# A change to a kernel

A Trainium2 kernel in raw Bass. Each change is traced through the code before it is run; then its result is given, and at the end why.

## The inputs

From the reference program:

~~~python
kernel_name = 'mk_early_fusion_d1_tok_img1024_r4_052d98'
~~~

The reference program's inputs, by name, type and shape:

~~~text
x: float32 [64, 3, 96, 96]
txt: float32 [64, 77, 256]
L0_tok_pixel_masks: float32 [4, 1, 168, 168]
L0_tok_conv_w: float32 [256, 3, 14, 14]
L0_tok_class_emb: float32 [256]
L0_tok_la_ln_q_g: float32 [256]
L0_tok_la_ln_q_b: float32 [256]
L0_tok_la_wq: float32 [256, 256]
L0_tok_la_ln_kv_g: float32 [256]
L0_tok_la_ln_kv_b: float32 [256]
L0_tok_la_wkv: float32 [256, 512]
L0_tok_la_proj_w: float32 [256, 256]
L0_tok_la_proj_b: float32 [256]
L0_tok_ga_ln_q_g: float32 [256]
L0_tok_ga_ln_q_b: float32 [256]
L0_tok_ga_wq: float32 [256, 256]
L0_tok_ga_ln_kv_g: float32 [256]
L0_tok_ga_ln_kv_b: float32 [256]
L0_tok_ga_wkv: float32 [256, 512]
L0_tok_ga_proj_w: float32 [256, 256]
L0_tok_ga_proj_b: float32 [256]
L0_tok_mod_w: float32 [256, 256]
L0_tok_mod_b: float32 [256]
L0_attn_ln_g: float32 [256]
L0_attn_ln_b: float32 [256]
L0_attn_w_qkv: float32 [256, 768]
L0_attn_b_qkv: float32 [768]
L0_attn_w_rel: float32 [16, 16]
L0_attn_w_out: float32 [256, 256]
L0_attn_b_out: float32 [256]
L0_ffn_expert_weights: float32 [2048, 2]
L0_ffn_expert_indices: int32 [2048, 2]
L0_ffn_w1_A: float32 [512, 256]
L0_ffn_w1_B: float32 [512, 1024]
L0_ffn_w2_A: float32 [512, 1024]
L0_ffn_w2_B: float32 [512, 256]
~~~

## The kernel

This version passes the check below. Parts that the changes do not touch are left out, as marked.

~~~python
from contextlib import ExitStack
import numpy as np
import concourse.bass as bass
from concourse import mybir
F32, I32 = mybir.dt.float32, mybir.dt.int32
ALU = mybir.AluOpType
ACT = mybir.ActivationFunctionType
X = mybir.AxisListType.X
NB, CIN, IMG = 64, 3, 96
C = 256
PS, CS, WIN = 14, 3, 2
NW = CS * CS
HW = WIN * WIN
TXT, T = 77, 82
H8, DH8 = 8, 32
NH, HD = 16, 16
HG, NT = 4, 4
GW = HG * T
NE, RANK, FF, TOPK = 8, 64, 1024, 2
NTOK = 2048
NTILE = 39
NSLOT = 48
EPS = 1e-5
PIX = CIN * PS * PS
PCH = 128
H_LOADS = ((0, 3), (3, 20), (20, 30), (30, 41))
class Semaphores:
    def __init__(self, nc, ctx):
        self.nc, self.ctx, self.made = nc, ctx, {}
    def __getitem__(self, name):
        if name not in self.made:
            self.made[name] = self.ctx.enter_context(self.nc.semaphore(name))
        return self.made[name]
def row(ap, parts):
    return ap.rearrange("(a n) -> a n", a=1).to_broadcast([parts, ap.shape[0]])
def tokenizer_block(nc, S, I, R, big, wqkv, cols, pout, cout, ident_all):
    NN = NTOK // 128 * TOPK
    HB = NB // 2
    GROUPS = ((0, 1), (1, 4), (4, 9), (9, 13), (13, 18))
# ... lines 40 to 57 left out
    with ExitStack() as ctx:
        def sb(name, shape, dt=F32):
            return ctx.enter_context(nc.sbuf_tensor(name, shape, dt))
        patches = big[0:PCH, 0:18 * 5 * 128].rearrange("p (n q t) -> p n q t", n=18, q=5)
        H = big[:, 0:NB * T // 128 * C].rearrange("p (n c) -> p n c", c=C)
# ... lines 63 to 83 left out
        PS8 = [ctx.enter_context(nc.psum_tensor(f"tk_ps{i}", [128, 512], F32)) for i in range(8)]
# ... lines 85 to 96 left out
        def gain(k, c):
            return cols[:, 4 * k + c:4 * k + c + 1]
        def shift(k):
            return cols[:, 4 * k + 2:4 * k + 4]
        def stat_of(item):
            kind, h, k = item
            return {"kv": 10 * h + 1 + k, "q": 10 * h, "lg": 20 + h, "gq": 22}[kind]
        block = ctx.enter_context(nc.Block())
        @block.sync
        def _(sp):
            sp.dma_start(ei[:].rearrange("p (n k) -> p n k", k=TOPK),
                         I["ff_expert_indices"].rearrange("(n p) k -> p n k", p=128)).then_inc(S["r_in"], 16)
            sp.dma_start(ew[:].rearrange("p (n k) -> p n k", k=TOPK),
                         I["ff_expert_weights"].rearrange("(n p) k -> p n k", p=128)).then_inc(S["r_in"], 16)
            sp.dma_start(steps[:], I["steps"]).then_inc(S["r_in"], 16)
# ... lines 112 to 148 left out
        def _(pool):
            pool.memset(mhalf[:], -0.5).then_inc(S["mhalf_set"], 1)
            pool.wait_ge(S["mhalf_set"], 1)
            def rstd(n):
                first, last = rs_order[n][0], rs_order[n][-1]
                a, b = stat_of(first), stat_of(last) + 1
                pool.wait_ge(S["mv_ready"], mv_count[last])
                pool.tensor_scalar(rs[:, a:b], mv[:, a:b, 1], EPS, 1.0, ALU.add, ALU.mult).then_inc(S["vareps"], 1)
                pool.wait_ge(S["vareps"], n + 1)
                pool.tensor_tensor(rs[:, a:b], rs[:, a:b], mhalf[:, 0:b - a], ALU.pow).then_inc(S["rs_ready"], 1)
            def add_patch(h, k):
                pool.wait_ge(S["pe_ready"], 9 * h + k + 1)
                if k > 1:
                    pool.wait_ge(S["red_sum"], 8 * h + k - 1)
                pool.tensor_tensor(red[:, h, :], pe[:, 0, :] if k == 1 else red[:, h, :], pe[:, k, :], ALU.add).then_inc(S["red_sum"], 1)
            def residual(h):
                pool.wait_ge(S["prw_in"], 16 * 7)
                pool.wait_ge(S["red_ready"], h + 1)
                pool.tensor_tensor(lout[:, h, :], red[:, h, :], pj_row[:], ALU.add).then_inc(S["res_row"], 1)
            def list_entries(lo, hi):
                for n in range(lo, hi):
                    pool.indirect_dma_start(out=slots, out_offset=bass.IndirectOffsetOnAxis(addri[:, n:n + 1], 0),
                                            in_=entry[:, n:n + 1], in_offset=None).then_inc(S["r_listed"], 16)
            rstd(0)
            for k in range(1, NW):
# ... lines 174 to 215 left out
            def shift_rows(k, w, cols_, dst):
                for c in range(2):
                    mm = te.matmul(dst, shiftb[:, k, c, :], w[:, c, cols_], start=(c == 0), stop=(c == 1))
                return mm
            def xnT(n):
                te.wait_ge(S["xn_ready"], n + 1)
                if n == 0:
                    te.wait_ge(S["ident_in"], 48)
                if n >= 2:
                    te.wait_ge(S["xT_ready"], n - 1)
                for c in range(2):
                    mm = te.transpose(PS8[2 + n % 2][:, c * 128:c * 128 + 128], xn[:, n % 2, c * 128:c * 128 + 128], ident_all[:])
                mm.then_inc(S["xT_ps"], 1)
# ... lines 229 to 255 left out
            def turn_agg(h):
                te.wait_ge(S["agg_ready"], h + 1)
                if h == 0:
                    te.wait_ge(S["shift_rows"], 4)
                else:
                    te.wait_ge(S["cout_ready"], 1)
                for c in range(2):
                    mm = te.transpose(PS8[4][:, c * 128:c * 128 + 128], agg[:, c * 128:c * 128 + 128], ident_all[:])
                mm.then_inc(S["tail_ps"], 1)
            def local_out(h):
                te.wait_ge(S["tail_act"], 4 * h + 1)
                te.wait_ge(S["prw_in"], 16 * 7)
                if h == 1:
                    te.wait_ge(S["tail_act"], 4)
                for c in range(2):
                    mm = te.matmul(PS8[5][:, 0:C], aggT[:, c, :], wpj[:, c, :], start=(c == 0), stop=(c == 1))
                mm.then_inc(S["tail_ps"], 1)
            def turn_lout(h):
                te.wait_ge(S["lout_ready"], h + 1)
                for c in range(2):
                    mm = te.transpose(PS8[4][:, c * 128:c * 128 + 128], lout[:, h, c * 128:c * 128 + 128], ident_all[:])
                mm.then_inc(S["tail_ps"], 1)
            def patch_out(h):
                te.wait_ge(S["tail_act"], 4 * h + 2)
                for c in range(2):
                    mm = te.matmul(PS8[5][:, 0:C], loutT[:, c, :], wmod[:, c, :], start=(c == 0), stop=(c == 1))
                mm.then_inc(S["tail_ps"], 1)
            def turn_weights(h):
                te.wait_ge(S["sg_ready"], h + 1)
                te.transpose(PS8[4][:, 0:H8], sg[:], ident_all[0:H8, 0:H8]).then_inc(S["tail_ps"], 1)
            def global_sum(h):
                te.wait_ge(S["prodg_ready"], h + 1)
                te.wait_ge(S["pout_ready"], h + 1)
                for c in range(2):
                    mm = te.matmul(PS8[5][:, c * HB:c * HB + HB], gv[:, c * 128:c * 128 + 128], sel[:], start=True, stop=True)
                mm.then_inc(S["tail_ps"], 1)
            def class_out(h):
                te.wait_ge(S["tail_act"], 4 * h + 4)
                for c in range(2):
                    mm = te.matmul(PS8[4][0:HB, 0:C], gaggT[:, c, :], gwpj[:, c, :], start=(c == 0), stop=(c == 1))
                mm.then_inc(S["tail_ps"], 1)
# ... lines 297 to 361 left out
            def copy_pe(n):
                act.wait_ge(S["conv_done"], n + 1)
                if n >= 9:
                    act.wait_ge(S["xn_ready"], place["kv", 0, n - 9] + 1)
                    act.wait_ge(S["red_sum"], 8)
                act.activation(pe[:, n % 9, :], PS8[n % 2][:, 0:C], ACT.Copy).then_inc(S["pe_ready"], 1)
            def copy_xT(n):
                act.wait_ge(S["xT_ps"], n + 1)
                if n >= 2:
                    act.wait_ge(S["proj_ps"], n - 1)
                act.activation(xT[:, n % 2, :, :], PS8[2 + n % 2][:, 0:256].rearrange("p (c t) -> p c t", c=2), ACT.Copy).then_inc(S["xT_ready"], 1)
            def copy_v(n):
                if items[n][0] != "kv":
                    return
                h, k = items[n][1:]
                act.wait_ge(S["proj_ps"], n + 1)
                if h == 1:
                    act.wait_ge(S["agg_ready"], 1)
                act.activation(kv[:, k, C:2 * C], PS8[n % 2][:, 0:C], ACT.Copy).then_inc(S["v_read"], 1)
            def exponent(h):
                act.wait_ge(S["sc_shifted"], h + 1)
                act.activation(sc[:], sc[:], ACT.Exp).then_inc(S["sc_exp"], 1)
            def copy_aggT(h):
                act.wait_ge(S["tail_ps"], 7 * h + 1)
                act.activation(aggT[:], PS8[4][:, 0:256].rearrange("p (c t) -> p c t", c=2), ACT.Copy).then_inc(S["tail_act"], 1)
            def copy_loutT(h):
                act.wait_ge(S["tail_ps"], 7 * h + 3)
                act.activation(loutT[:], PS8[4][:, 0:256].rearrange("p (c t) -> p c t", c=2), ACT.Copy).then_inc(S["tail_act"], 1)
            def global_exponent(h):
                act.wait_ge(S["sg_shifted"], h + 1)
                act.activation(sg[:], sg[:], ACT.Exp).then_inc(S["tail_act"], 1)
            def copy_gaggT(h):
                act.wait_ge(S["tail_ps"], 7 * h + 6)
                act.activation(gaggT[:], PS8[5][:, 0:2 * HB].rearrange("p (c b) -> p c b", c=2), ACT.Copy).then_inc(S["tail_act"], 1)
# ... lines 396 to 446 left out
        def _(v):
            def rchain(ins):
                rchain.n += 1
                ins.then_inc(S["r_step"], 1)
                v.wait_ge(S["r_step"], rchain.n)
# ... lines 452 to 459 left out
            for e in range(NE):
                ins = v.tensor_scalar(hit[:, e, :], ec[:], float(e), None, ALU.is_equal)
            ins.then_inc(S["r_hit"], 1)
            v.wait_ge(S["r_ps"], 1)
# ... lines 464 to 472 left out
            rchain(v.tensor_reduce(tef[:], past[:], X, ALU.add))
            rchain(v.tensor_scalar(tef[:], tef[:], float(NE - 1), None, ALU.min))
            rchain(v.tensor_copy(R["tile_expert"][:], tef[:]))
            rchain(v.tensor_tensor(base[:], tend[:], ntile[:], ALU.subtract))
            rchain(v.tensor_scalar(base[:], base[:], 128.0, None, ALU.mult))
            rchain(v.tensor_tensor(rank, upto, total, ALU.subtract))
            rchain(v.tensor_tensor(rank, rank, PS8[5][:, 0:NE * NN].rearrange("p (e n) -> p e n", e=NE), ALU.add))
# ... lines 480 to 483 left out
            rchain(v.tensor_copy(posi[:], pos[:]))
            v.tensor_scalar(ti[:], posi[:], 7, None, ALU.logical_shift_right)
            rchain(v.tensor_scalar(pi[:], posi[:], 127, None, ALU.bitwise_and))
            v.tensor_copy(tf[:], ti[:])
            rchain(v.tensor_copy(pf[:], pi[:]))
            rchain(v.scalar_tensor_tensor(out=addr[:], in0=pf[:], scalar=float(NSLOT), in1=tf[:], op0=ALU.mult, op1=ALU.add))
            v.tensor_copy(addri[:], addr[:]).then_inc(S["r_addr"], 1)
            def chain(ins):
                chain.n += 1
                ins.then_inc(S["tk_step"], 1)
                v.wait_ge(S["tk_step"], chain.n)
            chain.n = 0
            def statistics(item, src):
                k = stat_of(item)
                chain(v.bn_stats(stats[:, k, :], src))
                v.bn_aggr(mv[:, k, :], stats[:, k, :]).then_inc(S["mv_ready"], 1)
            def patch_stats(n):
                v.wait_ge(S["pe_ready"], n + 1)
                statistics(("kv", n // 9, n % 9), pe[:, n % 9, :])
            def mean_patch(h):
                v.wait_ge(S["red_sum"], 8 * h + 8)
                v.tensor_scalar(red[:, h, :], red[:, h, :], 1.0 / NW, None, ALU.mult).then_inc(S["red_ready"], 1)
                v.wait_ge(S["red_ready"], h + 1)
                statistics(("q", h, 0), red[:, h, :])
            def normalise(n):
                kind, h, k = items[n]
                src = {"kv": pe[:, k, :], "q": red[:, h, :], "gq": cls[:], "lg": lout[:, h, :]}[kind]
                m = stat_of(items[n])
                v.wait_ge(S["rs_ready"], rs_count[items[n]])
                if n >= 2:
                    v.wait_ge(S["xT_ps"], n - 1)
                v.tensor_scalar(xn[:, n % 2, :], src, mv[:, m, 0:1], rs[:, m:m + 1], ALU.subtract, ALU.mult).then_inc(S["xn_ready"], 1)
            def consume(n):
# ... lines 517 to 525 left out
                else:
                    if h == 1:
                        v.wait_ge(S["tail_ps"], 5)
                        v.wait_ge(S["tail_ps"], 6)
                    v.tensor_scalar(sg[:], bank[0:H8, C:C + 128], bs[:], None, ALU.add)
                    v.tensor_tensor(gv[:], bank[:, 0:C], gbv_row[:], ALU.add).then_inc(S["proj_read"], 1)
                v.wait_ge(S["proj_read"], n + 1)
            def dots(k):
                chain(v.tensor_tensor(kv[:, k, 0:C], kv[:, k, 0:C], qv[:], ALU.mult))
                chain(v.tensor_reduce(sc[:, k, :], kv[:, k, 0:C].rearrange("p (h d) -> p h d", h=H8), X, ALU.add))
            def softmax_shift():
                chain(v.tensor_scalar(sc[:], sc[:], float(C) ** -0.5, None, ALU.mult))
                chain(v.tensor_reduce(sx[:], sc[:].rearrange("p n h -> p h n"), X, ALU.max))
                v.tensor_tensor(sc[:], sc[:], sx[:].unsqueeze(1).to_broadcast([128, NW, H8]), ALU.subtract).then_inc(S["sc_shifted"], 1)
            def softmax_divide(h):
                v.wait_ge(S["sc_exp"], h + 1)
                chain(v.tensor_reduce(ssum[:], sc[:].rearrange("p n h -> p h n"), X, ALU.add))
                chain(v.reciprocal(rsum[:], ssum[:]))
                chain(v.tensor_tensor(sc[:], sc[:], rsum[:].unsqueeze(1).to_broadcast([128, NW, H8]), ALU.mult))
            def weigh(h):
                v.wait_ge(S["v_read"], NW * (h + 1))
                vals = kv[:, :, C:2 * C].rearrange("p n (h d) -> p n h d", h=H8)
                chain(v.tensor_tensor(vals, vals, sc[:].unsqueeze(3).to_broadcast([128, NW, H8, DH8]), ALU.mult))
            def window_sum(h):
                if h == 1:
                    v.wait_ge(S["tail_ps"], 1)
                vals = kv[:, :, C:2 * C]
                chain(v.tensor_tensor(vals[:, 0:4, :], vals[:, 0:4, :], vals[:, 4:8, :], ALU.add))
                chain(v.tensor_tensor(vals[:, 0:2, :], vals[:, 0:2, :], vals[:, 2:4, :], ALU.add))
                chain(v.tensor_tensor(vals[:, 0, :], vals[:, 0, :], vals[:, 1, :], ALU.add))
                chain(v.tensor_tensor(agg[:], vals[:, 0, :], vals[:, 8, :], ALU.add))
                v.tensor_tensor(agg[:], agg[:], bkv_row[:, C:2 * C], ALU.add).then_inc(S["agg_ready"], 1)
            def local_residual(h):
                v.wait_ge(S["tail_ps"], 7 * h + 2)
                v.wait_ge(S["res_row"], h + 1)
                v.tensor_tensor(lout[:, h, :], lout[:, h, :], PS8[5][:, 0:C], ALU.add).then_inc(S["lout_ready"], 1)
                v.wait_ge(S["lout_ready"], h + 1)
            def patch_row(h):
                v.wait_ge(S["tail_ps"], 7 * h + 4)
                v.tensor_tensor(pout[:, h, :], PS8[5][:, 0:C], mod_row[:], ALU.add).then_inc(S["pout_ready"], 1)
            def global_shift(h):
                s3 = sg[:].rearrange("p (w b) -> p w b", w=HW)
                chain(v.tensor_reduce(sgx[:], s3.rearrange("p w b -> p b w"), X, ALU.max))
                v.tensor_tensor(s3, s3, sgx[:].unsqueeze(1).to_broadcast([H8, HW, HB]), ALU.subtract).then_inc(S["sg_shifted"], 1)
            def global_divide(h):
                s3 = sg[:].rearrange("p (w b) -> p w b", w=HW)
                v.wait_ge(S["tail_act"], 4 * h + 3)
                chain(v.tensor_reduce(sgs[:], s3.rearrange("p w b -> p b w"), X, ALU.add))
                chain(v.reciprocal(sgr[:], sgs[:]))
                v.tensor_tensor(s3, s3, sgr[:].unsqueeze(1).to_broadcast([H8, HW, HB]), ALU.mult).then_inc(S["sg_ready"], 1)
            def global_weigh(h):
                v.wait_ge(S["tail_ps"], 7 * h + 5)
                g3 = gv[:].rearrange("p (h d) -> p h d", h=H8)
                v.tensor_tensor(g3, g3, PS8[4][:, 0:H8].unsqueeze(2).to_broadcast([128, H8, DH8]), ALU.mult).then_inc(S["prodg_ready"], 1)
            def class_row(h):
                v.wait_ge(S["tail_ps"], 7 * h + 7)
                v.tensor_tensor(cout[:, h, :], PS8[4][0:HB, 0:C], cls_row[:], ALU.add).then_inc(S["cout_ready"], 1)
# ... lines 583 to 631 left out
            normalise(12)
            chain(v.tensor_scalar(wgs0[:], wgs0[:], float(C) ** -0.5, None, ALU.mult))
            v.sem_inc(S["wgs_ready"], 1)
            for c in range(2):
                ins = v.tensor_scalar(wgs[:, c, :], wgs0[:, c, :], gain(3, c), None, ALU.mult)
            ins.then_inc(S["wgs_ready"], 1)
            mean_patch(1)
# ... lines 639 to 677 left out
            v.wait_ge(S["r_list_in"], 16)
            rchain(v.tensor_scalar(lst[:], R["slot_entry"][:], NTOK * TOPK - 1, None, ALU.min))
            rchain(v.tensor_scalar(R["slot_token"][:], lst[:], 1, None, ALU.logical_shift_right))
def attention_block(nc, S, I, A, W, H, ident_all, out):
    NTL = NB * T // 128
    NQ = NB // 4
    QT = 4 * T
    RH, RA, RV = 1024, 512, 3
# ... lines 686 to 688 left out
    def turned(b):
        return [n for n in range(NTL) if turn_at[n] == b]
    def projected(b):
        return [n for n in range(NTL) if last_of[n] == b - 3]
# ... lines 693 to 695 left out
    def valued(b):
        return [n for n in range(NTL) if first_of[n] == b + 1]
    def pieces(lo, size, ring):
        a = lo % ring
        first = min(size, ring - a)
        return [(a, 0, first)] + ([(0, first, size - first)] if first < size else [])
# ... lines 702 to 713 left out
    with ExitStack() as ctx:
        def sb(name, shape, dt=F32):
            return ctx.enter_context(nc.sbuf_tensor(name, shape, dt))
# ... lines 717 to 737 left out
        psS = ctx.enter_context(nc.psum_tensor("psS", [128, HG, 512], F32))
        psQ = ctx.enter_context(nc.psum_tensor("psQ", [128, 3, 512], F32))
        psO = ctx.enter_context(nc.psum_tensor("psO", [128, 512], F32))
        tokens = out.rearrange("b t c -> (b t) c")
        def bank(use):
            return psQ[:, place[use] % 3, :]
# ... lines 744 to 777 left out
            def prepare(n):
                pool.wait_ge(S["a_mv_ready"], n + 1)
                pool.tensor_scalar(rst[:, n % 4:n % 4 + 1], mv[:, n % 4, 1:2], 1.0 + EPS, EPS * EPS, ALU.mult, ALU.add).then_inc(S["a_var"], 1)
                pool.wait_ge(S["a_var"], n + 1)
                pool.tensor_tensor(rst[:, n % 4:n % 4 + 1], rst[:, n % 4:n % 4 + 1], mhalf[:], ALU.pow).then_inc(S["a_rst"], 1)
                pool.wait_ge(S["a_rst"], n + 1)
                if n >= 3:
                    pool.wait_ge(S["xT_done"], n - 2)
                pool.tensor_scalar(xh[:, n % 3, :], H[:, n, :], mv[:, n % 4, 0:1], rst[:, n % 4:n % 4 + 1],
                                   ALU.subtract, ALU.mult).then_inc(S["xh_ready"], 1)
            def add_row(n):
                pool.wait_ge(S["out_row_ready"], 1)
                pool.wait_ge(S["xh_ready"], n + 1)
                pool.tensor_tensor(H[:, n, :], H[:, n, :], out_row[:], ALU.add).then_inc(S["h_rowed"], 1)
            def add_project(n):
                pool.wait_ge(S["psQ_act"], by_act["project", n])
                pool.wait_ge(S["h_rowed"], n + 1)
                pool.tensor_tensor(H[:, n, :], H[:, n, :], po[:, n % 2, :], ALU.add).then_inc(S["res_ready"], 1)
# ... lines 796 to 814 left out
            def free(use):
                k = place[use]
                if k >= 3:
                    before = uses[k - 3]
                    if before[0] == "qk":
                        te.wait_ge(S["psQ_dve"], by_dve[before])
                    elif before[0] == "turn":
                        te.wait_ge(S["probT_ready"], before[1] + 1)
                    else:
                        te.wait_ge(S["psQ_act"], by_act[before])
            def xT(n):
                te.wait_ge(S["xh_ready"], n + 1)
                free(("xT", n))
                for c in range(2):
                    mm = te.transpose(bank(("xT", n))[:, 128 * c:128 * c + 128], xh[:, n % 3, 128 * c:128 * c + 128], ident_all[:])
                mm.then_inc(S["xT_done"], 1)
            def qk(q, j):
                te.wait_ge(S["psQ_act"], by_act["xT", tiles_of[q]])
                free(("qk", 4 * q + j))
                for a, lo, size in pieces(QT * q, QT, RH):
                    for c in range(2):
                        mm = te.matmul(bank(("qk", 4 * q + j))[:, lo:lo + size], wqkv[:, c, 128 * j:128 * j + 128], hT[:, c, a:a + size],
                                       start=(c == 0), stop=(c == 1))
                mm.then_inc(S["qk_done"], 1)
            def val(n):
                te.wait_ge(S["psQ_act"], by_act["xT", n])
                free(("val", n))
                a = 128 * n % RH
                for c in range(2):
                    mm = te.matmul(bank(("val", n))[:, 0:C], hT[:, c, a:a + 128], wv[:, c, :], start=(c == 0), stop=(c == 1))
                mm.then_inc(S["val_done"], 1)
            def scores(b):
                te.wait_ge(S["psQ_dve"], by_dve["qk", 4 * (b // 4) + 3])
                te.wait_ge(S["shifted"], 2 * b)
                par, cols = b // 4 % 2, slice(T * (b % 4), T * (b % 4) + T)
                for t in range(2):
                    for a in range(2):
                        s = (2 * t + a) * T
                        for g in range(HG):
                            rows = slice(32 * g, 32 * g + 32)
                            mm = te.matmul(psS[0:T, g, s:s + T], qT[rows, par, a, t, cols], kT[rows, par, a, t, cols],
                                           start=True, stop=True)
                mm.then_inc(S["scores_done"], 1)
            def turn(b, g):
                te.wait_ge(S["prob_ready"], 2 * b + g // 2 + 1)
                free(("turn", 4 * b + g))
                for s in range(4):
                    mm = te.transpose(bank(("turn", 4 * b + g))[0:T, s * T:s * T + T], prob[:, b % 2, g, s, :], ident_all[0:T, 0:T])
                mm.then_inc(S["turn_done"], 1)
            def weigh(b):
                te.wait_ge(S["probT_ready"], 4 * b + 4)
                te.wait_ge(S["v_in%d" % (b % 4)], 16 * v_pieces[b])
                if b == 0:
                    te.wait_ge(S["out_row_ready"], 1)
                te.wait_ge(S["attT_ready"], b)
                for h in range(NH):
                    k, s = h % 4, h // 4
                    mm = te.matmul(psO[32 * k:32 * k + 32, s * T:s * T + T], vv[:, b % 4, h, :],
                                   probT[:, b % 2, h % 8 // 2, 2 * (h // 8) + h % 2, :], start=True, stop=True, tile_position=(0, 32 * k))
                mm.then_inc(S["weigh_done"], 1)
            def turn_back(b):
                te.wait_ge(S["oT_ready"], b + 1)
                for s in range(4):
                    mm = te.transpose(psO[0:T, s * 128:s * 128 + 128], oT[:, s, :], ident_all[:])
                mm.then_inc(S["back_done"], 1)
            def turn_att(b):
                te.wait_ge(S["att_ready"], b + 1)
                for c in range(2):
                    mm = te.transpose(psO[:, c * T:c * T + T], att[:, 8 * c:8 * c + 8, :].rearrange("p h d -> p (h d)"), ident_all[0:T, 0:T])
                mm.then_inc(S["attT_ps"], 1)
            def project(n):
                te.wait_ge(S["attT_ready"], last_of[n] + 1)
                free(("project", n))
                a = 128 * n % RA
                for c in range(2):
                    mm = te.matmul(bank(("project", n))[:, 0:C], attT[:, c, a:a + 128], wout[:, c, :], start=(c == 0), stop=(c == 1))
                mm.then_inc(S["project_done"], 1)
# ... lines 892 to 926 left out
            def copy_xT(n):
                act.wait_ge(S["xT_done"], n + 1)
                gone, a = n - RH // 128, 128 * n % RH
                if gone >= 0:
                    act.wait_ge(S["val_done"], gone + 1)
                    act.wait_ge(S["qk_done"], 4 * ((128 * gone + 127) // QT + 1))
                act.activation(hT[:, :, a:a + 128], bank(("xT", n))[:, 0:256].rearrange("p (c t) -> p c t", c=2),
                               ACT.Copy).then_inc(S["psQ_act"], 1)
            def copy_val(n):
                act.wait_ge(S["val_done"], n + 1)
                if n >= RV:
                    for k in range(first_of[n - RV], last_of[n - RV] + 1):
                        act.wait_ge(S["v_in%d" % (k % 4)], 16 * v_pieces[k])
                act.activation(vs[:, n % RV, :, 0:HD], bank(("val", n))[:, 0:C].rearrange("p (h d) -> p h d", h=NH),
                               ACT.Copy).then_inc(S["psQ_act"], 1)
            def copy_oT(b):
                act.wait_ge(S["weigh_done"], b + 1)
                act.activation(oT[:].rearrange("p s t -> p (s t)"), psO[:, 0:4 * T], ACT.Copy).then_inc(S["oT_ready"], 1)
            def copy_attT(b):
                act.wait_ge(S["attT_ps"], b + 1)
                done = (T * b + T - RA + 127) // 128
                if done > 0:
                    act.wait_ge(S["project_done"], done)
                for a, lo, size in pieces(T * b, T, RA):
                    ins = act.activation(attT[:, :, a:a + size], psO[:, 0:2 * T].rearrange("p (c t) -> p c t", c=2)[:, :, lo:lo + size], ACT.Copy)
                ins.then_inc(S["attT_ready"], 1)
            def copy_project(n):
                act.wait_ge(S["project_done"], n + 1)
                if n >= 2:
                    act.wait_ge(S["res_ready"], n - 1)
                act.activation(po[:, n % 2, :], bank(("project", n))[:, 0:C], ACT.Copy).then_inc(S["psQ_act"], 1)
            def exponent(b, half):
                act.wait_ge(S["shifted"], 2 * b + half + 1)
                act.activation(prob[:, b % 2, 2 * half:2 * half + 2, :, :], prob[:, b % 2, 2 * half:2 * half + 2, :, :],
                               ACT.Exp).then_inc(S["prob_ready"], 1)
            def copy_probT(b, g):
                act.wait_ge(S["turn_done"], 4 * b + g + 1)
                if g == 0 and b >= 2:
                    act.wait_ge(S["weigh_done"], b - 1)
                act.activation(probT[:, b % 2, g, :, :].rearrange("p s t -> p (s t)"), bank(("turn", 4 * b + g))[0:T, 0:4 * T],
                               ACT.Copy).then_inc(S["probT_ready"], 1)
            for n in range(3):
                copy_xT(n)
            act.wait_ge(S["vv_ones"], 1)
            copy_val(0)
            for n in range(3, 6):
                copy_xT(n)
            for b in range(NB + 3):
                if 0 <= b - 2 < NB:
                    copy_oT(b - 2)
                if 0 <= b - 1 < NB:
                    copy_probT(b - 1, 0)
                for n in turned(b):
                    copy_xT(n)
                for n in valued(b):
                    copy_val(n)
                if 0 <= b - 1 < NB:
                    copy_probT(b - 1, 1)
                if b < NB:
                    exponent(b, 0)
                for n in projected(b):
                    copy_project(n)
                if 0 <= b - 1 < NB:
                    copy_probT(b - 1, 2)
                if b < NB:
                    exponent(b, 1)
                if 0 <= b - 1 < NB:
                    copy_probT(b - 1, 3)
                if 0 <= b - 2 < NB:
                    copy_attT(b - 2)
        @block.vector
        def _(v):
            def normal_stats(n):
                if n >= 4:
                    v.wait_ge(S["xh_ready"], n - 3)
                v.wait_ge(S["h_in%d" % sum(n >= lo for lo, _ in H_LOADS[1:])], 16)
                v.bn_stats(stats[:, n % 2, :], H[:, n, :]).then_inc(S["a_st"], 1)
                v.wait_ge(S["a_st"], n + 1)
                v.bn_aggr(mv[:, n % 4, :], stats[:, n % 2, :]).then_inc(S["a_mv_ready"], 1)
            def read_qk(q, j):
                v.wait_ge(S["qk_done"], 4 * q + j + 1)
                if q >= 2:
                    v.wait_ge(S["scores_done"], 4 * (q - 1))
                dst, scal, add, t = (qT, ownq, qadd, j) if j < 2 else (kT, own, kadd, j - 2)
                for a in range(2):
                    ins = v.scalar_tensor_tensor(out=dst[:, q % 2, a, t, :].rearrange("p (b t) -> p b t", b=4),
                                                 in0=bank(("qk", 4 * q + j))[:, 0:QT].rearrange("p (b t) -> p b t", b=4),
                                                 scalar=scal[:, a:a + 1], in1=add[:, a, t, :].unsqueeze(1).to_broadcast([128, 4, T]),
                                                 op0=ALU.mult, op1=ALU.add)
                ins.then_inc(S["psQ_dve"], 1)
            def shift(b, half):
                v.wait_ge(S["scores_done"], b + 1)
                if b >= 2:
                    v.wait_ge(S["turn_done"], 4 * (b - 1))
                s4 = psS[0:T, 2 * half:2 * half + 2, 0:4 * T].rearrange("p g (s t) -> p g s t", s=4)
                v.tensor_reduce(mx[:, half, :, :], s4, X, ALU.max).then_inc(S["max_ready"], 1)
                v.wait_ge(S["max_ready"], 2 * b + half + 1)
                v.tensor_tensor(prob[:, b % 2, 2 * half:2 * half + 2, :, :], s4,
                                mx[:, half, :, :].unsqueeze(3).to_broadcast([T, 2, 4, T]), ALU.subtract).then_inc(S["shifted"], 1)
            def normalise(b):
                v.wait_ge(S["back_done"], b + 1)
                v.wait_ge(S["attT_ps"], b)
                o3 = psO[0:T, :].rearrange("p (h e) -> p h e", h=NH)
                v.reciprocal(rden[:], o3[:, :, HD:HD + 1]).then_inc(S["rden_ready"], 1)
                v.wait_ge(S["rden_ready"], b + 1)
                v.tensor_tensor(att[:], o3[:, :, 0:HD], rden[:].to_broadcast([T, NH, HD]), ALU.mult).then_inc(S["att_ready"], 1)
            v.tensor_copy(bvb[:], bqkv[:, 4:6].unsqueeze(2).to_broadcast([128, 2, 128])).then_inc(S["bvb_ready"], 1)
            for n in range(3):
                normal_stats(n)
            v.wait_ge(S["a_w_in"], 16 * 7)
            v.tensor_scalar(ownq[:], own[:], float(HD) ** -0.5, None, ALU.mult).then_inc(S["a_step"], 1)
            v.wait_ge(S["a_step"], 1)
            for a in range(2):
                v.tensor_scalar(bown[:, a, 0:2], bqkv[:, 0:2], ownq[:, a:a + 1], None, ALU.mult)
                ins = v.tensor_scalar(bown[:, a, 2:4], bqkv[:, 2:4], own[:, a:a + 1], None, ALU.mult)
            ins.then_inc(S["a_step"], 1)
            v.wait_ge(S["a_step"], 2)
            for a in range(2):
                for t in range(2):
                    v.tensor_scalar(qadd[:, a, t, :], qrel[:, a, :], bown[:, a, t:t + 1], None, ALU.add)
                    ins = v.tensor_scalar(kadd[:, a, t, :], kt0[:, a, :], wrel[:, a, t, 0:1], bown[:, a, 2 + t:3 + t], ALU.mult, ALU.add)
            ins.then_inc(S["a_step"], 1)
            v.wait_ge(S["a_step"], 3)
            for a in range(2):
                for t in range(2):
                    ins = v.scalar_tensor_tensor(out=kadd[:, a, t, :], in0=kt1[:, a, :], scalar=wrel[:, a, t, 1:2], in1=kadd[:, a, t, :],
                                                 op0=ALU.mult, op1=ALU.add)
            ins.then_inc(S["a_step"], 1)
            v.wait_ge(S["a_step"], 4)
            v.wait_ge(S["out_row_ps"], 1)
            v.tensor_tensor(out_row[:], out_row[:], psO[:, 0:C], ALU.add).then_inc(S["out_row_ready"], 1)
            for j in range(4):
                read_qk(0, j)
            early = [n for n in range(NTL) if turn_at[n] - 2 < 0]
            for n in early[3:]:
                normal_stats(n)
            read_qk(1, 0)
            for b in range(NB + 3):
                if b < NB:
                    shift(b, 0)
                    shift(b, 1)
                if 0 <= b - 2 < NB:
                    normalise(b - 2)
                for n in turned(b + 2):
                    if n not in early:
                        normal_stats(n)
                if (b + 1) // 4 + 1 < NQ:
                    read_qk((b + 1) // 4 + 1, (b + 1) % 4)
def expert_block(nc, S, I, R, W, H, ident_all, out):
    NTL, NF, U = NTOK // 128, FF // 128, 4
    with ExitStack() as ctx:
        def sb(name, shape, dt=F32):
            return ctx.enter_context(nc.sbuf_tensor(name, shape, dt))
        w1aT, w1b, w2aT = W["w1aT"], W["w1b"], W["w2aT"]
        w2b = sb("w2b", [128, NE, C])
        w2bs = sb("w2bs", [128, 4, C])
        w1as = sb("w1as", [128, 3, 2, 2 * RANK]); w1bs = sb("w1bs", [128, 2, FF // 2]); w2as = sb("w2as", [128, 2, NF, RANK])
        xin = sb("xin", [128, 16, C]); xn = sb("f_xn", [128, 2, C]); xT = sb("f_xT", [128, 2, 2, 128])
        stats = sb("f_stats", [128, 4, 6]); mv = sb("f_mv", [128, 8, 2]); rs = sb("f_rs", [128, 8]); mhalf = sb("f_mhalf", [128, 4])
        t1T = sb("t1T", [128, 2, 128]); hT = sb("f_hT", [128, 2, NF, 128])
        t2 = sb("t2", [128, 2, 128]); yv = sb("yv", [128, 4, C])
        xg = H[:, 0:NTL, :]
        NHI = (NB * T // 128 - NTL) // TOPK
        yg_lo = H[:, NTL:NTL + TOPK * NHI, :].rearrange("p (n k) c -> p n k c", k=TOPK)
        yg_hi = sb("yg_hi", [128, NTL - NHI, TOPK, C])
        def yg(n, k):
            return yg_lo[:, n, k, :] if n < NHI else yg_hi[:, n - NHI, k, :]
        def yg_two(n):
            return yg_lo[:, n:n + 2, :, :] if n < NHI else yg_hi[:, n - NHI:n - NHI + 2, :, :]
        psX = ctx.enter_context(nc.psum_tensor("psX", [128, 512], F32))
        psT1 = ctx.enter_context(nc.psum_tensor("psT1", [128, 512], F32))
        psH = ctx.enter_context(nc.psum_tensor("psH", [128, 2, 2, 512], F32))
        psT2 = ctx.enter_context(nc.psum_tensor("psT2", [128, 512], F32))
        psY = ctx.enter_context(nc.psum_tensor("psY", [128, 512], F32))
        tokens = out.rearrange("b t c -> (b t) c")
        texp = R["tile_expert"]
        block = ctx.enter_context(nc.Block())
        @block.sync
        def _(sp):
            for half in range(2):
                sp.dma_start(w2b[RANK * half:RANK * half + RANK, :, :],
                             I["ff_w2_B"].rearrange("(e r) c -> r e c", r=RANK)).then_inc(S["w2b_in"], 16)
            for u in range(U):
                sp.wait_ge(S["y_sent%d" % u], 16 * len(range(u, NTILE, U)))
            rows = R["rows"][0:NTOK * TOPK, :].rearrange("(n p k) c -> p n k c", p=128, k=TOPK)
            for n in range(0, NTL, 2):
                sp.dma_start(yg_two(n), rows[:, n:n + 2, :, :]).then_inc(S["yg_in%d" % (n // 2)], 16)
            for n in range(0, NTL, 2):
                sp.wait_ge(S["res_even"], n // 2 + 1)
                sp.wait_ge(S["res_odd"], n // 2 + 1)
                sp.dma_start(tokens[n * 128:(n + 2) * 128, :].rearrange("(n p) c -> p n c", p=128), xg[:, n:n + 2, :]).then_inc(S["res_out"], 16)
            sp.wait_ge(S["res_out"], 16 * NTL // 2)
        @block.gpsimd
        def _(pool):
            pool.memset(mhalf[:], -0.5).then_inc(S["f_consts"], 1)
            def gather(j):
                if j >= 16:
                    pool.wait_ge(S["f_xn_ready"], j - 15)
                pool.indirect_dma_start(out=xin[:, j % 16, :], out_offset=None, in_=tokens[0:NTOK, :],
                                        in_offset=bass.IndirectOffsetOnAxis(R["slot_token"][:, j:j + 1], 0)
                                        ).then_inc(S["xin%d" % (j // 4 % 4)], 16)
            def rstd(j):
                a, b = j % 8, j % 8 + min(4, NTILE - j)
                pool.wait_ge(S["f_vareps"], j // 4 + 1)
                if j == 0:
                    pool.wait_ge(S["f_consts"], 1)
                pool.tensor_tensor(rs[:, a:b], rs[:, a:b], mhalf[:, 0:b - a], ALU.pow).then_inc(S["f_rs_ready"], 1)
            def scatter(j):
                pool.wait_ge(S["y_ready"], j + 1)
                pool.indirect_dma_start(out=R["rows"], out_offset=bass.IndirectOffsetOnAxis(R["slot_entry"][:, j:j + 1], 0),
                                        in_=yv[:, j % 4, :], in_offset=None).then_inc(S["y_sent%d" % (j % 4)], 16)
            for j in range(4):
                gather(j)
            rstd(0)
            for j in range(4, 8):
                gather(j)
            rstd(4)
            for j in range(8, 12):
                gather(j)
            for j in range(NTILE):
                if j + 12 < NTILE:
                    gather(j + 12)
                if j % 4 == 0 and j + 8 < NTILE:
                    rstd(j + 8)
                if j >= 2:
                    scatter(j - 2)
            scatter(NTILE - 2)
            scatter(NTILE - 1)
            for n in range(1, NTL, 2):
                pool.wait_ge(S["first_added"], n + 1)
                pool.wait_ge(S["second_weighed"], n + 1)
                pool.tensor_tensor(xg[:, n, :], xg[:, n, :], yg(n, 1), ALU.add).then_inc(S["res_odd"], 1)
        @block.tensor
        def _(te):
            def A(j):
                te.wait_ge(S["f_xn_ready"], j + 1)
                if j >= 1:
                    te.wait_ge(S["f_xT_ready"], j)
                for c in range(2):
                    mm = te.transpose(psX[:, c * 128:c * 128 + 128], xn[:, j % 2, c * 128:c * 128 + 128], ident_all[:])
                mm.then_inc(S["f_xT_ps"], 1)
            def B(j):
                te.wait_ge(S["f_xT_ready"], j + 1)
                te.wait_ge(S["w1as_ready"], j + 1)
                if j >= 1:
                    te.wait_ge(S["t1_ready"], j)
                for c in range(2):
                    mm = te.matmul(psT1[:, 0:128], w1as[:, j % 3, c, :], xT[:, j % 2, c, :], start=(c == 0), stop=(c == 1))
                mm.then_inc(S["t1_ps"], 1)
            def hidden(j):
                te.wait_ge(S["t1_ready"], j + 1)
                te.wait_ge(S["w1bs_ready"], j + 1)
                if j >= 2:
                    te.wait_ge(S["gelu_ready"], j - 1)
                for f in range(NF // 2):
                    for half in range(2):
                        rows = slice(RANK * half, RANK * half + RANK)
                        mm = te.matmul(psH[:, j % 2, half, f * 128:f * 128 + 128], w1bs[rows, j % 2, f * 128:f * 128 + 128],
                                       t1T[rows, j % 2, :], start=True, stop=True)
                mm.then_inc(S["h_ps"], 1)
            def D(j):
                te.wait_ge(S["gelu_ready"], j + 1)
                te.wait_ge(S["w2as_ready"], j + 1)
                if j >= 1:
                    te.wait_ge(S["t2_ready"], j)
                for f in range(NF // 2):
                    for half in range(2):
                        mm = te.matmul(psT2[RANK * half:RANK * half + RANK, 0:128], w2as[:, j % 2, f + 4 * half, :], hT[:, j % 2, f + 4 * half, :],
                                       start=(f == 0), stop=(f == NF // 2 - 1))
                mm.then_inc(S["t2_ps"], 1)
            def Y(j):
                te.wait_ge(S["t2_ready"], j + 1)
                te.wait_ge(S["w2bs_ready"], j + 1)
                if j >= 1:
                    te.wait_ge(S["y_ready"], j)
                te.matmul(psY[:, 0:C], t2[:, j % 2, :], w2bs[:, j % 2, :],
                          start=True, stop=True).then_inc(S["y_ps"], 1)
            A(0)
            B(0)
            A(1)
            B(1)
            A(2)
            hidden(0)
            B(2)
            A(3)
            for j in range(NTILE):
                if j + 1 < NTILE:
                    hidden(j + 1)
                D(j)
                if j + 3 < NTILE:
                    B(j + 3)
                if j >= 1:
                    Y(j - 1)
                if j + 4 < NTILE:
                    A(j + 4)
            Y(NTILE - 1)
        @block.scalar
        def _(act):
            def copy_xT(j):
                act.wait_ge(S["f_xT_ps"], j + 1)
                if j >= 2:
                    act.wait_ge(S["t1_ps"], j - 1)
                act.activation(xT[:, j % 2, :, :], psX[:, 0:256].rearrange("p (c t) -> p c t", c=2), ACT.Copy).then_inc(S["f_xT_ready"], 1)
            def copy_t1(j):
                act.wait_ge(S["t1_ps"], j + 1)
                if j >= 2:
                    act.wait_ge(S["h_ps"], j - 1)
                act.activation(t1T[:, j % 2, :], psT1[:, 0:128], ACT.Copy).then_inc(S["t1_ready"], 1)
            def gelu(j):
                act.wait_ge(S["h_ps"], j + 1)
                if j >= 2:
                    act.wait_ge(S["t2_ps"], j - 1)
                act.activation(hT[:, j % 2, :, :], psH[:, j % 2, :, :].rearrange("p h (f t) -> p (h f) t", f=4),
                               ACT.Gelu).then_inc(S["gelu_ready"], 1)
            def copy_y(j):
                act.wait_ge(S["y_ps"], j + 1)
                if j >= 4:
                    act.wait_ge(S["y_sent%d" % (j % 4)], 16 * (j // 4))
                act.activation(yv[:, j % 4, :], psY[:, 0:C], ACT.Copy).then_inc(S["y_ready"], 1)
            copy_xT(0)
            copy_t1(0)
            copy_xT(1)
            copy_t1(1)
            copy_xT(2)
            gelu(0)
            copy_t1(2)
            copy_xT(3)
            for j in range(NTILE):
                if j + 1 < NTILE:
                    gelu(j + 1)
                if j + 3 < NTILE:
                    copy_t1(j + 3)
                if j >= 1:
                    copy_y(j - 1)
                if j + 4 < NTILE:
                    copy_xT(j + 4)
            copy_y(NTILE - 1)
            for n in range(NTL):
                if n % 2 == 0:
                    act.wait_ge(S["yg_in%d" % (n // 2)], 16)
                act.activation(yg(n, 1), yg(n, 1), ACT.Copy,
                               scale=R["weight"][:, 2 * n + 1:2 * n + 2]).then_inc(S["second_weighed"], 1)
        @block.vector
        def _(v):
            def statistics(j):
                n = min(4, NTILE - j)
                v.wait_ge(S["xin%d" % (j // 4 % 4)], 64 * (j // 16) + 16 * n)
                for k in range(j, j + n):
                    v.bn_stats(stats[:, k % 4, :], xin[:, k % 16, :]).then_inc(S["f_st"], 1)
                v.wait_ge(S["f_st"], j + n)
                for k in range(j, j + n):
                    v.bn_aggr(mv[:, k % 8, :], stats[:, k % 4, :]).then_inc(S["f_mv_ready"], 1)
                v.wait_ge(S["f_mv_ready"], j + n)
                v.tensor_scalar(rs[:, j % 8:j % 8 + n], mv[:, j % 8:j % 8 + n, 1], EPS, None, ALU.add).then_inc(S["f_vareps"], 1)
            def normalise(j):
                v.wait_ge(S["f_rs_ready"], j // 4 + 1)
                if j >= 2:
                    v.wait_ge(S["f_xT_ps"], j - 1)
                v.tensor_scalar(xn[:, j % 2, :], xin[:, j % 16, :], mv[:, j % 8, 0:1], rs[:, j % 8:j % 8 + 1],
                                ALU.subtract, ALU.mult).then_inc(S["f_xn_ready"], 1)
            def expert(j):
                return v.value_load(texp[0:1, j:j + 1], min_val=0, max_val=NE - 1)
            def own_w1a(j, e):
                if j >= 3:
                    v.wait_ge(S["t1_ps"], j - 2)
                v.tensor_copy(w1as[:, j % 3, :, :], w1aT[:, bass.ds(e, 1), :, :, :].rearrange("p a c d r -> p (a c) (d r)")).then_inc(S["w1as_ready"], 1)
            def own_w1b(j, e):
                if j >= 2:
                    v.wait_ge(S["h_ps"], j - 1)
                v.tensor_copy(w1bs[:, j % 2, :], w1b[:, bass.ds(e, 1), :].rearrange("p a c -> p (a c)")).then_inc(S["w1bs_ready"], 1)
            def own_w2a(j, e):
                if j >= 2:
                    v.wait_ge(S["t2_ps"], j - 1)
                v.tensor_copy(w2as[:, j % 2, :, :], w2aT[:, bass.ds(e, 1), :, :].rearrange("p a c r -> p (a c) r")).then_inc(S["w2as_ready"], 1)
            def own_w2b(j, e):
                if j >= 2:
                    v.wait_ge(S["y_ps"], j - 1)
                v.tensor_copy(w2bs[:, j % 2, :], w2b[:, bass.ds(e, 1), :].rearrange("p a c -> p (a c)")).then_inc(S["w2bs_ready"], 1)
            def copy_t2(j):
                v.wait_ge(S["t2_ps"], j + 1)
                if j >= 2:
                    v.wait_ge(S["y_ps"], j - 1)
                v.tensor_copy(t2[:, j % 2, :], psT2[:, 0:128]).then_inc(S["t2_ready"], 1)
            held = {}
            statistics(0)
            normalise(0)
            normalise(1)
            v.wait_ge(S["w2b_in"], 32)
            for j in range(4):
                held[j] = expert(j)
                if j < 3:
                    own_w1a(j, held[j])
                if j < 2:
                    own_w1b(j, held[j])
                if j < 1:
                    own_w2a(j, held[j])
            normalise(2)
            statistics(4)
            normalise(3)
            own_w1a(3, held[3])
            normalise(4)
            for j in range(NTILE):
                if j + 4 < NTILE:
                    held[j + 4] = expert(j + 4)
                if j + 1 < NTILE:
                    own_w2a(j + 1, held[j + 1])
                if j + 2 < NTILE:
                    own_w1b(j + 2, held[j + 2])
                if j + 4 < NTILE:
                    own_w1a(j + 4, held[j + 4])
                own_w2b(j, held[j])
# ... lines 1338 to 1352 left out
def shape_constants():
    half = HD // 2
    pos = np.arange(T, dtype=np.float64)[None, :]
    freq = np.exp(np.arange(0, HD, 2, dtype=np.float64) * (-np.log(10000.0) / HD))[:, None]
    sin, cos = np.sin(pos * freq), np.cos(pos * freq)
    qrel, kt0, kt1 = (np.zeros((128, 2, T), np.float32) for _ in range(3))
    own = np.zeros((128, 2), np.float32)
    for a in range(2):
        for g in range(HG):
# ... lines 1362 to 1365 left out
            kt0[lo + half:lo + HD, a], kt1[lo + half:lo + HD, a] = -sin, cos
    nn = NTOK // 128 * TOPK
    n, k = np.arange(nn) // TOPK, np.arange(nn) % TOPK
    entry = ((n * 128 + np.arange(128)[:, None]) * TOPK + k).astype(np.int32)
    unfilled = (NTOK * TOPK + np.arange(NSLOT) * 128 + np.arange(128)[:, None]).astype(np.int32)
    steps = np.concatenate([np.arange(NSLOT), 128 * np.arange(nn)]).astype(np.float32)
    keep = np.ones((NE, nn), np.float32)
    keep[:, 0] = 0
    return {"entry": entry, "unfilled": unfilled, "steps": np.tile(steps, (128, 1)), "keep": np.tile(keep, (128, 1, 1)),
            "upper": np.triu(np.ones((128, 128), np.float32), 1), "ident": np.eye(128, dtype=np.float32),
            "sel": np.tile(np.eye(NB // 2, dtype=np.float32), (HW, 1)), "qrel": qrel, "kt0": kt0, "kt1": kt1,
            "own": own}
def patch_rows(x):
    s = CS * PS
    a = np.asarray(x)[:, :, :WIN * s, :WIN * s].reshape(2, NB // 2, CIN, WIN, CS, PS, WIN, CS, PS)
    a = a.transpose(2, 5, 8, 0, 4, 7, 3, 6, 1).reshape(PIX, 2 * NW, 128)
    a = np.concatenate([a, np.zeros((5 * PCH - PIX, 2 * NW, 128), a.dtype)])
    return a.reshape(5, PCH, 2 * NW, 128).transpose(1, 2, 0, 3)
def conv_rows(w):
    a = np.asarray(w).reshape(C, PIX).T
    a = np.concatenate([a, np.zeros((5 * PCH - PIX, C), a.dtype)])
    return a.reshape(5, PCH, C).transpose(1, 0, 2)
def columns(inputs):
    names = ["L0_tok_%s_ln_%s_%s" % (s, w, p) for s in ("la", "ga") for w in ("q", "kv") for p in "gb"]
    return np.concatenate([np.asarray(inputs[n]).reshape(-1, 128).T for n in names + ["L0_attn_ln_g", "L0_attn_ln_b", "L0_attn_b_qkv"]], axis=1)
def relative_rows(w_rel):
    half = HD // 2
    laid = np.zeros((128, 2, 2, 2), np.float32)
    for a in range(2):
        for g in range(HG):
            for k in range(2):
                lo = 32 * g + HD * (1 - a) + half * k
                for t in range(2):
                    for par in range(2):
                        laid[lo:lo + half, a, t, par] = w_rel[par::2, 8 * t + 2 * g + a]
    return laid
def build(nc, I, out):
    with ExitStack() as ctx:
        S = Semaphores(nc, ctx)
        ident_all = ctx.enter_context(nc.sbuf_tensor("ident_all", [128, 128], F32))
        R = {"list": nc.dram_tensor("slot_list", (128, NSLOT), I32, kind="Internal").ap(),
             "rows": nc.dram_tensor("entry_rows", (NTOK * TOPK + NSLOT * 128, C), F32, kind="Internal").ap(),
             "fused": nc.dram_tensor("fused_rows", (NB * T, C), F32, kind="Internal").ap(),
             "weight": ctx.enter_context(nc.sbuf_tensor("entry_weight", [128, NTOK // 128 * TOPK], F32)),
             "tile_expert": ctx.enter_context(nc.sbuf_tensor("tile_expert", [128, NSLOT], I32)),
             "slot_entry": ctx.enter_context(nc.sbuf_tensor("slot_entry", [128, NSLOT], I32)),
             "slot_token": ctx.enter_context(nc.sbuf_tensor("slot_token", [128, NSLOT], I32))}
        with ExitStack() as front:
            cols = front.enter_context(nc.sbuf_tensor("cols", [128, 26], F32))
            wqkv = front.enter_context(nc.sbuf_tensor("wqkv", [128, 2, 3 * C], F32))
            big = front.enter_context(nc.sbuf_tensor("big", [128, 18 * 5 * 128], F32))
            H = big[:, 0:NB * T // 128 * C].rearrange("p (n c) -> p n c", c=C)
            pout = front.enter_context(nc.sbuf_tensor("pout", [128, 2, C], F32))
            cout = front.enter_context(nc.sbuf_tensor("cout", [NB // 2, 2, C], F32))
            tokenizer_block(nc, S, I, R, big, wqkv, cols, pout, cout, ident_all)
            W = {name: front.enter_context(nc.sbuf_tensor("ex_" + name, shape, F32))
# ... lines 1422 to 1425 left out
def kernel(**inputs):
# ... lines 1427 to 1430 left out
    def give(name, a):
        a = np.ascontiguousarray(a)
        arrays["in_" + name] = a
        I[name] = nc.dram_tensor("in_" + name, a.shape, mybir.dt.from_np(a.dtype), kind="ExternalInput").ap()
# ... lines 1435 to 1448 left out
    out = nc.dram_tensor("out", (NB, T, C), F32, kind="ExternalOutput").ap()
# ... lines 1450 to 1453 left out
~~~

## The check

Each version is built for the chip and then run in the instruction-level simulator with its race detector on. The run must end, and the outputs must be finite and agree with the reference within bounds. A version can fail by a data race, a semaphore race, a deadlock, NaN or inf, wrong values, a read of memory that it has not written, or a refusal by the build. The simulator fills memory that was never written with NaN and refuses most reads of bytes that still belong to an earlier tile.

## Change 1, to the kernel above

~~~diff
--- before.py
+++ after.py
@@ -1134,7 +1134,7 @@
             def scatter(j):
                 pool.wait_ge(S["y_ready"], j + 1)
                 pool.indirect_dma_start(out=R["rows"], out_offset=bass.IndirectOffsetOnAxis(R["slot_entry"][:, j:j + 1], 0),
-                                        in_=yv[:, j % 4, :], in_offset=None).then_inc(S["y_sent%d" % (j % 4)], 16)
+                                        in_=yv[:, j % 4, :], in_offset=None, bounds_check=NTOK * TOPK - 1, oob_is_err=False, compute_op=ALU.add).then_inc(S["y_sent%d" % (j % 4)], 16)
             for j in range(4):
                 gather(j)
             rstd(0)
~~~

### Trace

1. The diff has one hunk, in `scatter(j)` of the expert block's gpsimd program. The indirect DMA from `yv[:, j % 4, :]` to DRAM `R["rows"]` gains `bounds_check=NTOK * TOPK - 1, oob_is_err=False` (limit 4095) and `compute_op=ALU.add`. It touches `R["rows"]`, `R["slot_entry"]`, `yv` and `y_sent0..3`. No shape, wait or increment count changes.

2. Bounds first. `R["rows"]` has NTOK * TOPK + NSLOT * 128 = 4096 + 6144 = 10240 rows. `entry` gives (n * 128 + p) * 2 + k, which is 0..4095 and each value once. `unfilled` gives 4096 + slot * 128 + p, which is at least 4096. With limit 4095, real entries land and padding rows are skipped without error. Is a skipped row needed later? The reader is `rows = R["rows"][0:NTOK * TOPK, :]`, which covers rows 0..4095 only. The padding rows are read by no printed line, so this half drops only unused writes.

3. Do the semaphore counts still hold when rows are dropped? `copy_y(j)` waits `y_sent%d` at 16 * (j // 4): for j=4 it is y_sent0 >= 16, for j=20 it is 80, for j=38 it is y_sent2 >= 144. Sync waits 16 * len(range(u, 39, 4)): 160 for u = 0, 1, 2 and 144 for u = 3. The Trainium skill states that on the software path all 16 engines post their increment whatever the transfer shape. It does not say how skipped rows are counted; the DMA keeps its `.then_inc(..., 16)`, so nothing printed shows a lost count.

4. Legality of the add: the issuer is `pool`, and the Trainium skill allows accumulation during a DMA only on the GpSimd path. The source `yv` (written from PSUM by `act.activation(yv[:, j % 4, :], psY[:, 0:C], ACT.Copy)`) and the destination `R["rows"]` are both F32, so no cast is involved. No printed rule makes the build refuse it.

5. Now the added read. An accumulating DMA reads its destination, adds, and writes it back. Question: could two scatters in flight touch the same row? Scatters 0, 1, 2, 3 use four semaphores, and `scatter(j)` waits only `y_ready >= j + 1`, so several can overlap. The skill warns that accumulates beside another access of the same bytes lose data, and that a repeated index within one DMA keeps one addend. The indices below 4096 come one per (token, k) from `entry`, each placed at one slot address, so the rows are disjoint across and within tiles. The placement lines are partly left out, but the passing kernel needs one row per entry. No overlap follows from this.

6. What does the destination hold before the first add? Trip j=0: `scatter(0)` is called in the loop at j=2; it waits `y_ready >= 1` and then forms rows[e] = rows[e] + yv[p, 0]. `R["rows"]` is `nc.dram_tensor("entry_rows", ..., kind="Internal")`. The printed uses of `R["rows"]` are this scatter and sync's load into `yg_two(n)`. No printed line zeroes it, and the old plain scatter wrote each row in full, so it required no clearing. A clearing in the left-out lines cannot be excluded, but nothing printed depends on one.

7. Middle trip j=20 and last trip j=38 behave alike: each real row is met once, so each add finds the never-written content. The simulator fills such memory with NaN, and NaN + y = NaN. Every row 0..4095 therefore ends as NaN, not only the last tiles.

8. Following it onward: after the `y_sent` waits, sync loads `rows[:, n:n + 2, :, :]` into `yg`. Act scales `yg(n, 1)` by `R["weight"]`, still NaN. Pool does `xg[:, n, :] + yg(n, 1)` for odd n, and sync stores `xg` to `tokens`. No select or clamp stands on this printed path, so its arithmetic would keep a NaN. The lines for the first half of `yg` are left out, but the odd-n path suffices.

9. Does the ordering of `yv` reuse change? `copy_y(4)` still waits `y_sent0 >= 16` before overwriting slot 0, and the DMA's source read is the same. That closes at the same wait.

10. Ranking: the add onto the unwritten Internal tensor happens on every schedule and on the first scatter. It shows as NaN in the accumulated rows and in the output; a report naming the unwritten read itself is the nearest alternative. The dropped padding rows are harmless. The forecast is NaN, with a small remainder for a start value of zero, under which each single add would give the right result.

Verdict before the run: it produces NaN or inf (chance of passing: 8 in 100).

### Result

The version produced NaN or inf.

~~~text
NonfiniteError: entry_rows has 131072 nan elements, 100%
~~~

## Trying a fix

Steps 6 and 7 found it. The 131072 NaN elements of `entry_rows` match the first sync load into `yg_two(0)`: 128 * 2 * 2 * 256, hence 100% of that read. Rows 0..4095 need zeros before the first add; `yg_hi` is idle until its load and can supply them.

~~~diff
--- before.py
+++ after.py
@@ -1107,4 +1107,9 @@
                 sp.dma_start(w2b[RANK * half:RANK * half + RANK, :, :],
                              I["ff_w2_B"].rearrange("(e r) c -> r e c", r=RANK)).then_inc(S["w2b_in"], 16)
+            sp.wait_ge(S["f_consts"], 2)
+            for n in range(4):
+                sp.dma_start(R["rows"][1024 * n:1024 * n + 1024, :].rearrange("(p k) c -> p k c", k=8),
+                             yg_hi[:].rearrange("p n k c -> p (n k) c")).then_inc(S["rows_cleared"], 16)
+            sp.wait_ge(S["rows_cleared"], 64)
             for u in range(U):
                 sp.wait_ge(S["y_sent%d" % u], 16 * len(range(u, NTILE, U)))
@@ -1120,4 +1125,5 @@
         def _(pool):
             pool.memset(mhalf[:], -0.5).then_inc(S["f_consts"], 1)
+            pool.memset(yg_hi[:], 0.0).then_inc(S["f_consts"], 1)
             def gather(j):
                 if j >= 16:
@@ -1130,7 +1136,9 @@
                 pool.wait_ge(S["f_vareps"], j // 4 + 1)
                 if j == 0:
-                    pool.wait_ge(S["f_consts"], 1)
+                    pool.wait_ge(S["f_consts"], 2)
                 pool.tensor_tensor(rs[:, a:b], rs[:, a:b], mhalf[:, 0:b - a], ALU.pow).then_inc(S["f_rs_ready"], 1)
             def scatter(j):
+                if j == 0:
+                    pool.wait_ge(S["rows_cleared"], 64)
                 pool.wait_ge(S["y_ready"], j + 1)
                 pool.indirect_dma_start(out=R["rows"], out_offset=bass.IndirectOffsetOnAxis(R["slot_entry"][:, j:j + 1], 0),
~~~

Four DMAs of 1024 rows clear all 4096 rows that are read, and `scatter(0)` waits for their full count of 64, so each single add starts from zero. The waits on `f_consts` count both memsets. No SBUF is added, and sync waits 64 before reloading `yg_hi`. One semaphore is new. The remaining risk is that the detector objects to overlapping accumulating scatters. Chance of passing: 77 in 100.

The patched version passed the check.

The run confirms that zeros before the first add cure the fault, with accumulate and limit both kept; the patched version was not run on a chip. No overlap report appeared. Sync's own wait on `rows_cleared` is redundant: the `y_sent` waits after it count scatters that are issued only after `scatter(0)` has waited for the same 64. `rstd(0)` now also waits for the `yg_hi` memset, which it does not need, and `scatter(0)` for the clearing. No other printed place needs mending.

## Why change 1 failed

The deciding rule comes from the code and from the Trainium skill's DMA page: an accumulating DMA reads its destination before it writes, so every destination row must already hold a defined value. Before the change the plain scatter overwrote each row, which protected these lines without any clearing.

A chip would likely be harmed too: whatever the DRAM held, possibly results of an earlier execution, would be added to the expert rows (not run).

The trace in hindsight. The forecast was right, by the real cause. Step 6 decided it. Recounted and confirmed: 4096 + 6144 = 10240 rows, entries 0..4095, final waits of 160 and 144, and `copy_y` waits of 16, 80 and 144.

The count in the message fits sync's first load in step 8, which covers rows 0..511. The run stopped there, so the later rows of step 7 and the rest of the path to the output were not observed.

Step 6 left open a clearing in left-out lines; the message rules out one that covers the rows it counts. Step 2 judged the bounds limit harmless from the printed lines, and step 3 left the counting of skipped rows open; the patched version keeps both arguments and completes, which settles them for the simulator alone. Step 5 rested partly on left-out placement lines; the patched version keeps the overlapping adds and passes.

To carry over. When a DMA gains an accumulate operation, look for the write that gives every destination element it touches the intended starting value; a destination that was only overwritten before may have none.
